# A change to a kernel

A Trainium2 kernel in raw Bass. Each change is traced through the code before it is run; then its result is given, and at the end why.

## The inputs

From the reference program:

~~~python
kernel_name = 'mk_seq_preln_d1_jaxref_r4_e22d92'
~~~

The reference program's inputs, by name, type and shape:

~~~text
L0_attn_x: float32 [4, 2048, 256]
L0_attn_mask: int32 [4, 512]
L0_attn_Wq: float32 [256, 256]
L0_attn_bq: float32 [256]
L0_attn_Wk: float32 [256, 256]
L0_attn_bk: float32 [256]
L0_attn_Wv: float32 [256, 256]
L0_attn_bv: float32 [256]
L0_attn_Wo: float32 [256, 256]
L0_attn_bo: float32 [256]
L0_ffn_router_w: float32 [8, 256]
L0_ffn_w1: float32 [8, 512, 256]
L0_ffn_b1: float32 [8, 512]
L0_ffn_w2: float32 [8, 256, 512]
L0_ffn_b2: float32 [8, 256]
~~~

## The kernel

This version passes the check below. Parts that the changes do not touch are left out, as marked.

~~~python
import math
from contextlib import ExitStack
import concourse.bass as bass
from concourse import mybir
F32, F16, BF16 = mybir.dt.float32, mybir.dt.float16, mybir.dt.bfloat16
I32, U32 = mybir.dt.int32, mybir.dt.uint32
ACT = mybir.ActivationFunctionType
ALU = mybir.AluOpType
AX = mybir.AxisListType
P = 128
B, S, D = 4, 2048, 256
H, HD = 16, 16
E, F = 8, 512
T = B * S
C = 128
STEPS = S // C
KC = D // P
VC = HD + 1
HC = H // KC
PAIRS = H // 2
STACK = 3 * 2 * HD
FC = F // P
MT = 256
# ... lines 24 to 34 left out
C_POW, C_LN, C_PAD, C_TOKEN, C_END = 280, 284, 285, 287, 287 + STEPS * B
H_TRI, H_ONES, H_END = 0, 128, 256
B_IDENT, B_MASK, B_BLOCK, B_END = 0, P, P + C, P + C + KC * HC * VC
def constants():
# ... lines 39 to 49 left out
    f[:, C_TOKEN:] = p[:, None] + (C * np.arange(STEPS)[:, None] + S * np.arange(B)).reshape(-1)
# ... lines 51 to 55 left out
    b[:, B_MASK:B_MASK + C] = np.where(p[:, None] <= p, 0.0, -1e30)
    b[:, B_BLOCK:] = np.tile(np.repeat(p[:, None] // HD == np.arange(HC), VC, axis=1), (1, KC))
    return f, h, b
def build(nc, x, wqkvo, bqk, bv, bo, rw, w1, b1, w2, b2, cf, ch, cb, out):
    qk_dram = nc.dram_tensor("qk_parts", (2, 2, 4, P, B * C), F16, kind="Internal").ap()
    xg_dram = nc.dram_tensor("expert_in", (ROWS, ROW), F32, kind="Internal").ap()
    x_steps = x.rearrange("(b i p) d -> i p b d", b=B, p=C)
    out_steps = out[0:T].rearrange("(b i p) d -> i p b d", b=B, p=C)
    with ExitStack() as ctx:
        def sem(name):
            return ctx.enter_context(nc.semaphore(name))
        def sb(name, shape, dt, where=ctx):
            return where.enter_context(nc.sbuf_tensor(name, shape, dt))
        def ps(name):
            return ctx.enter_context(nc.psum_tensor(name, [P, 512], F32))
        w1s = sb("w1s", [P, 2, E * KC, F], F16)
        was = sb("was", [P, 2, 4, KC, D], F16)
        cfs = sb("cfs", [P, C_END], F32)
# ... lines 74 to 79 left out
        att = ExitStack()
        kst = sb("kst", [P, 2, PAIRS, B * C], F16, att)
        qst = sb("qst", [P, 2, PAIRS, 2, B * C], F16, att)
        ahl = sb("ahl", [P, 2, 2, H * C], F16, att)
        vhl = sb("vhl", [P, 2, 2, B, H * VC], F16, att)
        v = sb("v", [P, 2, B, H, VC], F32, att)
        qf = sb("qf", [P, 2, 2, B * C], F32, att)
        kf = sb("kf", [P, 2, B * C], F32, att)
        qkhl = sb("qkhl", [P, 2, 4, B * C], F16, att)
# ... lines 89 to 93 left out
        rws = sb("rws", [P, KC, E], F32, att)
# ... lines 95 to 102 left out
        mv2 = sb("mv2", [P, B, 2], F32, att)
        ve2 = sb("ve2", [P, B], F32, att)
        rs2 = sb("rs2", [P, B], F32, att)
        xn = sb("xn", [P, B, D], F32, att)
        xT = sb("xT", [P, 2, KC, B * C], F16, att)
        et = sb("et", [P, 2, B * C], F32, att)
        lt = sb("lt", [P, 2, B * C], F32, att)
        kn = sb("kn", [P, B, D], F32, att)
        state = sb("state", [P, B, KC, HC * VC], F32, att)
        ut = sb("ut", [P, KC * HC * VC], F32, att)
        rden = sb("rden", [P, 2, H], F32, att)
        at = sb("at", [P, D], F32, att)
# ... lines 115 to 121 stand in the diff
        ixf = sb("ixf", [P, B, 2], F32, att)
        pd = sb("pd", [P, 2, B], F32, att)
        oh = sb("oh", [P, B, 2, E], F32, att)
        cnt = sb("cnt", [P, B, E], F16, att)
        ctmp = sb("ctmp", [P, E], F16, att)
        carry = sb("carry", [P, E], F16, att)
        pos = sb("pos", [P, B, E], F32, att)
        sel = sb("sel", [P, B, 2, E], F32, att)
        slf = sb("slf", [P, 2 * B], F32, att)
        cur = sb("cur", [P, 2, 2 * B], I32, att)
        tiles_f = sb("tiles_f", [P, 3, E], F32, att)
        tiles_i = sb("tiles_i", [P, E], I32, att)
# ... lines 134 to 140 left out
        token_col = xn2[:].bitcast(I32)
# ... lines 142 to 146 left out
        gT = sb("gT", [P, 2, 2, KC * MT], F16, moe)
# ... lines 148 to 150 left out
        either = sb("either", [P, 2, 2], F32, moe)
        row_prob = sb("row_prob", [P, NT, 2], F32, moe)
        row_token = sb("row_token", [P, NT, 2], I32, moe)
        to_token = sb("to_token", [P, 2, 2], I32, moe)
        moe.close()
        pF = [ps("pF0"), ps("pF1")]
        pS = [ps("pS0"), ps("pS1")]
        pO = ps("pO")
        pA = ps("pA")
        pU = ps("pU")
        pR = ps("pR")
        ident = cfs[:, C_IDENT:C_IDENT + P]
# ... lines 163 to 171 stand in the diff
        wsplit_hi = sem("wsplit_hi")
        wsplit_lo = sem("wsplit_lo")
        bias_prep = sem("bias_prep")
        ones_set = sem("ones_set")
        zero_set = sem("zero_set")
        qst_zero = sem("qst_zero")
        pads_set, pads_out = sem("pads_set"), sem("pads_out")
        x_in = sem("x_in")
        ln1_st, ln1_mv, ln1_ve, ln1_rs = sem("ln1_st"), sem("ln1_mv"), sem("ln1_ve"), sem("ln1_rs")
        ln2_st, ln2_mv, ln2_ve, ln2_rs = sem("ln2_st"), sem("ln2_mv"), sem("ln2_ve"), sem("ln2_rs")
        xn_done, xr_in, xr_done = sem("xn_done"), sem("xr_in"), sem("xr_done")
# ... lines 183 to 193 left out
        xn2_done, xn2T_ps, xn2T_done, lg_ps = sem("xn2_done"), sem("xn2T_ps"), sem("xn2T_done"), sem("lg_ps")
        rt = sem("rt")
        top_gap, top_exp = sem("top_gap"), sem("top_exp")
        cnt_done, carry_done, pos_ps = sem("cnt_done"), sem("carry_done"), sem("pos_ps")
        slot_done = sem("slot_done")
        scat_out = [sem("scat_out0"), sem("scat_out1")]
        tot_ps, tail_done, tail_out, tab = sem("tot_ps"), sem("tail_done"), sem("tail_out"), sem("tab")
        TAB = 14
        RT = 11
        def front_of(j, c):
            return 2 * j + c, j + c // 2
# ... lines 205 to 211 stand in the diff
                    body(j, c)
            for c in range(LOOP1, END):
                body(0, c)
        def real(j, c):
            return not isinstance(j, int) or 0 <= c < STEPS
        xg_in = [sem("xg_in0"), sem("xg_in1")]
        w2_in = [sem(f"w2_in{n}") for n in range(E // 2)]
        b2_in, w2_hi, w2_lo = sem("b2_in"), sem("w2_hi"), sem("w2_lo")
        gt_ps, gt_hi, gt_lo, h_ps = sem("gt_ps"), sem("gt_hi"), sem("gt_lo"), sem("h_ps")
        gelu, g_hi, g_lo, y_ps = sem("gelu"), sem("g_hi"), sem("g_lo"), sem("y_ps")
        which, meta, y_biased, y_done = sem("which"), sem("meta"), sem("y_biased"), sem("y_done")
# ... lines 223 to 225 left out
        rows_T = [pR, pF[0]]
        hidden = [pS, [pO, pA]]
        y_bank = [pU, pF[1]]
        def tiles(engine, body, first=-2):
            for c in range(first, 2):
                body(0, c)
            with engine.Fori(0, (NT - 5) // 2) as j:
                for c in (2, 3):
                    body(j, c)
            for c in range(2 + (NT - 5) // 2 * 2, NT):
                body(0, c)
        def is_tile(j, c):
            return not isinstance(j, int) or 0 <= c < NT
        def feature_rows(m, par):
            return qf[:, par, m] if m < 2 else kf[:, m - 2]
        def carry_wait(engine):
            engine.sem_inc(passed[engine.engine], 1)
        block = ctx.enter_context(nc.Block())
# ... lines 244 to 250 stand in the diff
            sp.dma_start(bos[:], bo.partition_broadcast(P)).then_inc(consts_in, 16)
# ... lines 252 to 261 stand in the diff
                if ro:
                    sp.wait_ge(x1_done, 4 * r + 4)
                    sp.dma_start(out_steps[bass.ds(r, 1)].rearrange("i p b d -> p (i b) d"), x1[:]).then_inc(x1_out, 16)
                if fr:
                    par = c % 2
                    sp.dma_start(xr[:, par], x_steps[bass.ds(i, 1)].rearrange("i p b d -> p (i b) d")).then_inc(xr_in, 16)
                    sp.wait_ge(qk_hi, 4 * i + 4)
                    sp.wait_ge(qk_lo, 4 * i + 4)
                    if c >= 2:
                        sp.wait_ge(stack_in[par], 144 * (j + c // 2))
                    sp.dma_start(qk_dram[par].rearrange("h m p n -> p (h m) n"),
# ... lines 273 to 276 left out
                    else:
                        sp.wait_ge(wsplit_lo, 4)
                        sp.wait_ge(qst_zero, 2)
                    rows = qk_dram[par].rearrange("h (t k) p n -> h t (k p) n", t=2)
                    for part in range(3):
# ... lines 282 to 284 left out
                        for e in range(2):
                            r0 = 2 * HD * part + HD * e
                            sp.dma_start(qst[r0:r0 + HD, par, :, e], src[e]).then_inc(stack_in[par], 16)
                if fr and nx:
# ... lines 289 to 296 left out
                if c == STEPS:
                    for n in range(W2Q):
                        sp.wait_ge(*((sc_ps, 16 * STEPS) if n < W2Q // 2 else (o_ps, 4 * STEPS)))
                        sp.dma_start(w2raw[:, n * W2E:(n + 1) * W2E].rearrange("p e f d -> p (e f d)"),
                                     w2[:, n * W2E * FC * D:(n + 1) * W2E * FC * D]).then_inc(w2_in[n], 16)
                    sp.wait_ge(u_ps, 4 * STEPS)
                    sp.dma_start(b2s[:].rearrange("p e d -> p (e d)"), b2.partition_broadcast(P)).then_inc(b2_in, 16)
            iterations(sp, body)
# ... lines 305 to 311 left out
            for n in range(2):
                sp.wait_ge(scat_out[n], 128 * STEPS // 2)
# ... lines 314 to 316 left out
                    return
                row = sp.value_load(table[0:1, 0, bass.ds(t, 1)], min_val=0, max_val=ROWS - MT)
                if c >= 2:
                    sp.wait_ge(gt_ps, t - 1)
                    sp.wait_ge(meta, t - 1)
                sp.dma_start(xg[:, c % 2], xg_dram[bass.ds(row, MT), :].rearrange("(s p) d -> p s d", p=P)).then_inc(xg_in[c % 2], 16)
            tiles(sp, load, 0)
        @block.tensor
        def _(pe):
            def split3(out, lhs, rhs, n, first=True):
                terms = [(a, b_, k) for a, b_ in ((0, 0), (0, 1), (1, 0)) for k in range(n)]
# ... lines 328 to 339 stand in the diff
                    if k == 0:
                        pe.wait_ge(xn_done, 4 * i + 4)
                    if c >= 1:
                        pe.wait_ge(v_done, 2 * i - 1 + k)
                    for b in range(B):
                        mm = nc.tensor.transpose(pF[k][:, b * C:(b + 1) * C], xn[:, b, k * P:(k + 1) * P], ident)
                    mm.then_inc(xT_ps, 1)
                def project(m):
                    if m == 0:
                        pe.wait_ge(xT_lo, 2 * i + 2)
                        if c == 0:
# ... lines 351 to 354 left out
                    split3(pF[m % 2][:], lambda a, k: was[:, a, w, k, k0:k0 + P], lambda a, k: xT[:, a, k], KC).then_inc(qk_ps, 1)
                def values(n):
                    pe.wait_ge(qk_lin, 4 * i + 3 + n)
                    for b in (2 * n, 2 * n + 1):
                        mm = split3(pF[n][:, (b % 2) * D:(b % 2 + 1) * D], lambda a, k: xT[:, a, k, b * C:(b + 1) * C],
                                    lambda a, k: was[:, a, 2, k], KC)
                    mm.then_inc(v_ps, 1)
                def k_rows(n):
# ... lines 363 to 368 left out
                    for b in (2 * n, 2 * n + 1):
                        for k in range(KC):
                            c0 = (b % 2) * D + k * P
                            mm = nc.tensor.transpose(pU[:, c0:c0 + P], kf[:, k, b * C:(b + 1) * C], ident)
                    mm.then_inc(kn_ps, 1)
                def scores(b, n):
# ... lines 375 to 379 left out
                    o = pS[n % 2]
                    nc.tensor.matmul(o[:], ident16, mask16, start=True, stop=False, skip_group_check=True)
                    for e in range(2):
                        pr = 2 * n + e
                        mm = nc.tensor.matmul(o[:, e * 2 * C:(e + 1) * 2 * C], kst[0:STACK, sp_, pr, b * C:(b + 1) * C],
                                              qst[0:STACK, sp_, pr, :, b * C:(b + 1) * C], start=False, stop=(e == 1),
                                              skip_group_check=True)
                    mm.then_inc(sc_ps, 1)
                def attend(b):
# ... lines 389 to 395 left out
                    for k in range(KC):
                        nc.tensor.matmul(pO[:, k * HC * VC:(k + 1) * HC * VC], qf[:, sp_, k, b * C:(b + 1) * C], state[:, b, k],
# ... lines 398 to 400 left out
                    for h in range(H):
                        for a, b_ in ((0, 0), (0, 1), (1, 0)):
                            mm = nc.tensor.matmul(pO[:, h * VC:(h + 1) * VC], ahl[:, b % 2, a, h * C:(h + 1) * C],
                                                  vhl[:, sp_, b_, b, h * VC:(h + 1) * VC], start=False,
                                                  stop=(h == H - 1 and a == 1), skip_group_check=True)
                    mm.then_inc(o_ps, 1)
# ... lines 407 to 409 left out
                    for k in range(KC):
                        mm = nc.tensor.matmul(pU[:, k * HC * VC:(k + 1) * HC * VC], kn[:, b, k * P:(k + 1) * P],
                                              v[:, sp_, b, k * HC:(k + 1) * HC].rearrange("p h c -> p (h c)"), start=True, stop=True)
                    mm.then_inc(u_ps, 1)
                def out_transpose(s, b):
                    g = 4 * s + b
                    pe.wait_ge(at_done, g + 1)
                    for k in range(KC):
                        mm = nc.tensor.transpose(pA[:, k * C:(k + 1) * C], at[:, k * P:(k + 1) * P], ident)
                    mm.then_inc(aT_ps, 1)
                def out_project(s, b):
                    g = 4 * s + b
                    pe.wait_ge(aT_lo, g + 1)
                    if not (first_s and b == 0):
                        pe.wait_ge(x1_done, g)
# ... lines 425 to 442 stand in the diff
                    pe.wait_ge(cnt_done, q + 1)
                    if c != 3:
                        pe.wait_ge(carry_done, q)
                    else:
                        pe.wait_ge(zero_set, 2)
                    o = pR[:, POS:POS + B * E]
                    nc.tensor.matmul(o, chs[:, H_TRI:H_TRI + P], cnt[:].rearrange("p b e -> p (b e)"), start=True, stop=False,
                                     skip_group_check=True)
                    for d in range(1, B):
                        nc.tensor.matmul(o[:, d * E:], chs[:, H_ONES:H_ONES + P],
                                         cnt[:, 0:B - d].rearrange("p b e -> p (b e)"), start=False, stop=False,
                                         skip_group_check=True)
                    nc.tensor.matmul(o, chs[:, H_ONES:H_ONES + P], carry[:].unsqueeze(1).to_broadcast([P, B, E]), start=False,
                                     stop=True, skip_group_check=True).then_inc(pos_ps, 1)
                if fr:
                    x_transposes(0)
                    x_transposes(1)
                if bk:
                    scores(0, 0)
                    k_rows(0)
                if ro:
                    out_transpose(r, 3)
                if bk:
# ... lines 466 to 471 stand in the diff
                    scores(0, 2)
                if ro:
                    out_project(r, 3)
                if fr:
                    project(1)
                if bk:
                    scores(0, 3)
                    k_rows(1)
                    scores(1, 0)
                if fr:
                    project(2)
                if bk:
                    attend(0)
                    scores(1, 1)
                if fr:
                    project(3)
                if bk:
                    out_transpose(s, 0)
                    scores(1, 2)
                if ro:
                    route_transpose(0)
                if bk:
                    scores(1, 3)
                    out_project(s, 0)
                if ro:
                    route_logits(0)
                    route_transpose(1)
# ... lines 499 to 502 left out
                if ro:
                    route_logits(1)
                    route_transpose(2)
                if fr:
                    values(0)
# ... lines 508 to 510 left out
                if ro:
                    route_logits(2)
                    route_transpose(3)
                if bk:
                    scores(2, 3)
                    out_project(s, 1)
                    scores(3, 0)
                    attend(2)
                    scores(3, 1)
                if ro:
                    route_logits(3)
                if bk:
                    out_transpose(s, 2)
                    scores(3, 2)
                    out_project(s, 2)
                    scores(3, 3)
                if fr:
# ... lines 528 to 533 stand in the diff
            pe.wait_ge(slot_done, STEPS)
            nc.tensor.matmul(pR[:, 0:E], chs[:, H_ONES:H_ONES + P], carry[:], start=True, stop=True).then_inc(tot_ps, 1)
            def tile(j, c):
                t, th = front_of(j, c)
                def hidden_layer():
                    p1 = (c + 1) % 2
                    e = pe.value_load(table[0:1, 1, bass.ds(t + 1, 1)], min_val=0, max_val=E - 1)
                    pe.wait_ge(gt_lo, t + 2)
                    if c == -1:
                        pe.wait_ge(w1_lo, E * KC)
                    if c + 1 >= 2:
                        pe.wait_ge(gelu, 4 * t)
                    for f in range(FC):
                        mm = split3(hidden[p1][f // 2][:, (f % 2) * MT:(f % 2 + 1) * MT],
                                    lambda a, k: w1s[:, a, bass.ds(e * KC + k, 1), f * P:(f + 1) * P].rearrange("p e f -> p (e f)"),
                                    lambda a, k: gT[:, p1, a, k * MT:(k + 1) * MT], KC)
                        if f % 2:
                            mm.then_inc(h_ps, 1)
                def turn():
# ... lines 553 to 555 left out
                    for k in range(KC):
                        for s in range(MT // P):
                            mm = nc.tensor.transpose(rows_T[c % 2][:, k * MT + s * P:k * MT + (s + 1) * P],
                                                     xg[:, c % 2, s, k * P:(k + 1) * P], ident)
                    mm.then_inc(gt_ps, 1)
                def second_layer():
# ... lines 562 to 567 left out
                    for s in range(MT // P):
                        mm = split3(y_bank[c % 2][:, s * D:(s + 1) * D], lambda a, f: ghl[:, c % 2, a, f, s * P:(s + 1) * P],
                                    lambda a, f: w2s[:, a, bass.ds(e, 1), f].rearrange("p e d -> p (e d)"), FC)
                    mm.then_inc(y_ps, 1)
# ... lines 572 to 574 left out
                    turn()
                if is_tile(j, c):
                    second_layer()
            pe.wait_ge(tab, TAB)
            tiles(pe, tile)
        @block.scalar
        def _(act):
            raw = kst[:].bitcast(F32).rearrange("p a b c -> p (a b c)")[:, 0:4 * KC * D]
            act.dma_start(raw.rearrange("p (w n) -> p w n", w=4 * KC),
                          wqkvo.rearrange("w (k p) n -> p (w k) n", p=P)).then_inc(raw_in, 16)
            act.dma_start(cbs[:], cb).then_inc(consts_in, 16)
            act.wait_ge(raw_in, 16)
# ... lines 587 to 599 stand in the diff
                    if c >= 2:
                        act.wait_ge(u_ps, 4 * s)
                    nc.scalar.activation(kn[:, 2 * n:2 * n + 2].rearrange("p b d -> p (b d)"), pU[:], ACT.Copy).then_inc(kn_done, 1)
                def score_hi(b, n):
                    g = 16 * s + 4 * b + n
                    act.wait_ge(sc_ps, g + 1)
                    if n == 0 and not (c == 1 and b < 2):
                        act.wait_ge(o_ps, 4 * s + b - 1)
                    nc.scalar.activation(ahl[:, b % 2, 0, n * 4 * C:(n + 1) * 4 * C], pS[n % 2][:], ACT.Relu).then_inc(sc_hi, 1)
                def x_hi(k):
                    act.wait_ge(xT_ps, 2 * i + k + 1)
                    if c >= 1:
                        act.wait_ge(v_ps, 2 * i)
                    nc.scalar.activation(xT[:, 0, k], pF[k][:], ACT.Copy).then_inc(xT_hi, 1)
                def feature_in(m):
# ... lines 615 to 618 left out
                    nc.scalar.activation(e_, pF[m % 2][:], ACT.Relu, bias=negb[:, m:m + 1], scale=-1.0 / WS).then_inc(qk_neg, 1)
                    nc.scalar.activation(l_, pF[m % 2][:], ACT.Relu, bias=linb[:, m:m + 1], scale=QS / WS).then_inc(qk_lin, 1)
                def feature_exp(m):
                    e_ = et[:, m % 2]
                    act.wait_ge(qk_neg, 8 * i + 2 * m + 1)
                    nc.scalar.activation(e_, e_, ACT.Exp, bias=cfs[:, C_LN:C_LN + 1], scale=-1.0).then_inc(qk_neg, 1)
                def feature(m):
                    feature_in(m)
                    feature_exp(m)
                def qk_high(m):
                    act.wait_ge(qk_f, 4 * i + m + 1)
                    if c >= 1:
                        act.wait_ge(qk_out, 16 * i)
                    nc.scalar.activation(qkhl[:, 0, m], feature_rows(m, par), ACT.Copy).then_inc(qk_hi, 1)
                def v_high():
                    act.wait_ge(v_done, 2 * i + 2)
                    if c >= 2:
                        act.wait_ge(o_ps, 4 * (i - 1))
                    nc.scalar.activation(vhl[:, par, 0].rearrange("p b n -> p (b n)"),
                                         v[:, par].rearrange("p b h c -> p (b h c)"), ACT.Copy).then_inc(v_hi, 1)
# ... lines 639 to 647 stand in the diff
                    nc.scalar.activation(aT[:, 0].rearrange("p k n -> p (k n)"), pA[:, 0:KC * C], ACT.Copy).then_inc(aT_hi, 1)
                def w1_high():
                    act.wait_ge(w1_in, 16 * i + 16)
                    nc.scalar.activation(w1s[:, 0, bass.ds(i, 1)].rearrange("p i f -> p (i f)"), w1raw[:], ACT.Copy,
                                         scale=WS).then_inc(w1_hi, 1)
                if fr:
                    x_hi(0)
                    x_hi(1)
                if bk:
                    score_hi(0, 0)
# ... lines 658 to 671 stand in the diff
                if bk:
                    score_hi(0, 2)
                if fr:
                    feature(1)
                if bk:
                    score_hi(0, 3)
                    kn_rows(1)
                if fr:
                    qk_high(0)
                if bk:
                    score_hi(1, 0)
                if fr:
                    feature(2)
                    qk_high(1)
                if bk:
                    score_hi(1, 1)
                if bk:
                    out_hi(s, 0)
                if fr:
# ... lines 691 to 700 stand in the diff
                    qk_high(2)
                if ro:
                    row_copy(1)
                if bk:
                    score_hi(2, 0)
                if fr:
                    qk_high(3)
                if bk:
                    score_hi(2, 1)
                if ro:
                    row_copy(2)
# ... lines 712 to 714 left out
                if ro:
                    row_copy(3)
# ... lines 717 to 724 left out
                if fr:
                    v_high()
            def w2_high(n):
                act.wait_ge(w2_in[n], 16)
                nc.scalar.activation(w2s[:, 0, n * W2E:(n + 1) * W2E].rearrange("p e f d -> p (e f d)"),
                                     w2raw[:, n * W2E:(n + 1) * W2E].rearrange("p e f d -> p (e f d)"), ACT.Copy,
                                     scale=WS).then_inc(w2_hi, 1)
            iterations(act, body)
            for n in range(2, W2Q):
                w2_high(n)
            def tile(j, c):
# ... lines 736 to 745 left out
                if is_tile(j, c + 2):
# ... lines 747 to 749 left out
                    nc.scalar.activation(gT[:, c % 2, 0], rows_T[c % 2][:], ACT.Copy).then_inc(gt_hi, 1)
                if is_tile(j, c + 1):
# ... lines 752 to 754 left out
                    nc.scalar.activation(ghl[:, p1, 0].rearrange("p f n -> p (f n)"), g[:, p1].rearrange("p f n -> p (f n)"),
                                         ACT.Copy).then_inc(g_hi, 1)
# ... lines 757 to 759 left out
        def _(dve):
# ... lines 761 to 773 left out
                dve.wait_ge(x1_done, 4 * s + b + 1)
                V.bn_stats(st2[:, b], x1[:, b]).then_inc(ln2_st, 1)
            def norm1_stats(i, c):
                dve.wait_ge(x_in, 16 * i + 16)
                for b in range(B):
                    V.bn_stats(st1[:, b], xs[:, b]).then_inc(ln1_st, 1)
                norm_moments(i, st1, mv1, ve1, (ln1_st, ln1_mv, ln1_ve))
            def norm1_apply(i, c, half):
                if half == 0:
                    dve.wait_ge(ln1_rs, i + 1)
                    if c >= 1:
# ... lines 785 to 796 stand in the diff
                    cols = slice(n * 4 * C, (n + 1) * 4 * C)
                    V.scalar_tensor_tensor(ahl[:, b % 2, 1, cols], pS[n % 2][:], 0.0, ahl[:, b % 2, 0, cols], ALU.max,
                                           ALU.subtract).then_inc(sc_lo, 1)
                def x_lo(k):
                    dve.wait_ge(xT_hi, 2 * i + k + 1)
                    V.tensor_tensor(xT[:, 1, k], pF[k][:], xT[:, 0, k], ALU.subtract).then_inc(xT_lo, 1)
                def norm2_apply():
                    dve.wait_ge(ln2_rs, r + 1)
                    if c >= 4:
                        dve.wait_ge(scat_out[rp], 128 * rh)
                    for b in range(B):
                        V.tensor_scalar(xn2[:, rp, b, 0:D], x1[:, b], mv2[:, b, 0:1], rs2[:, b:b + 1], ALU.subtract,
                                        ALU.mult).then_inc(xn2_done, 1)
# ... lines 810 to 821 left out
                def state_part(b):
# ... lines 823 to 826 left out
                    V.tensor_tensor(ut[:], pU[:, 0:KC * HC * VC], block_mask, ALU.mult).then_inc(ut_done, 1)
                def out_lo(s, b):
                    g = 4 * s + b
                    dve.wait_ge(aT_hi, g + 1)
                    V.tensor_tensor(aT[:, 1].rearrange("p k n -> p (k n)"), pA[:, 0:KC * C], aT[:, 0].rearrange("p k n -> p (k n)"),
                                    ALU.subtract).then_inc(aT_lo, 1)
                def residual(s, b, buffer):
                    g = 4 * s + b
                    dve.wait_ge(wo_ps, g + 1)
                    if b == 0:
                        dve.wait_ge(xr_done, s + 1)
                        if c >= 2:
                            dve.wait_ge(x1_out, 16 * s)
                            dve.wait_ge(xn2_done, 4 * s)
                    V.scalar_tensor_tensor(x1[:, b], pA[:, D:2 * D], 1.0 / WS, xr[:, buffer, b], ALU.mult, ALU.add).then_inc(x1_done, 1)
                    stats2(s, b)
                def values(n):
                    dve.wait_ge(v_ps, 2 * i + 1 + n)
                    if c >= 2 and n == 0:
                        dve.wait_ge(u_ps, 4 * (i - 1))
                    V.scalar_tensor_tensor(v[:, par, 2 * n:2 * n + 2, :, 0:HD],
                                           pF[n][:].rearrange("p (b h c) -> p b h c", b=2, h=H), 1.0 / WS,
                                           bvs[:].rearrange("p (h c) -> p h c", h=H).unsqueeze(1).to_broadcast([P, 2, H, HD]),
                                           ALU.mult, ALU.add).then_inc(v_done, 1)
# ... lines 851 to 855 left out
                def router():
                    links[0] = 0
                    dve.wait_ge(lg_ps, 4 * r + 4)
                    link(r, V.tensor_copy(lg[:].rearrange("p b e -> p (b e)"), pR[:, LOGITS:LOGITS + B * E]))
# ... lines 860 to 869 left out
                    link(r, V.tensor_tensor(oh[:].rearrange("p b t e -> p (b t) e"),
                                            cfs[:, C_IOTA8:C_IOTA8 + E].unsqueeze(1).to_broadcast([P, 2 * B, E]),
                                            ixf[:].rearrange("p b t -> p (b t)").unsqueeze(2).to_broadcast([P, 2 * B, E]), ALU.is_equal))
                    V.tensor_tensor(cnt[:], oh[:, :, 0], oh[:, :, 1], ALU.add).then_inc(cnt_done, 1)
                def row_data():
                    links[0] = 5
                    V.tensor_copy(token_col[:, qp, :, TOKEN], cfs[:, bass.ds(q * B + C_TOKEN, B)])
                    V.tensor_copy(xn2[:, qp, :, FIRST], ixf[:, :, 0])
# ... lines 878 to 880 left out
                    V.tensor_copy(xn2[:, qp, :, PROB1], pd[:, 0])
                    V.tensor_tensor(xn2[:, qp, :, PROB2], pd[:, 0], pd[:, 1], ALU.mult)
                def router_slots():
                    dve.wait_ge(pos_ps, q + 1)
                    caps = cfs[:, C_CAPS:C_CAPS + E].unsqueeze(1).to_broadcast([P, B, E])
                    link(q, V.tensor_tensor(pos[:], pR[:, POS:POS + B * E].rearrange("p (b e) -> p b e", b=B), caps, ALU.add))
# ... lines 887 to 890 left out
                    V.tensor_copy(cur[:, qp], slf[:]).then_inc(slot_done, 1)
# ... lines 892 to 899 left out
                if fr:
# ... lines 901 to 904 left out
                if ro:
# ... lines 906 to 908 left out
                if sc:
# ... lines 910 to 913 left out
                if ro:
# ... lines 915 to 922 left out
                if ro:
                    norm2_apply()
                if c == STEPS + 1:
# ... lines 926 to 930 left out
                if fr:
# ... lines 932 to 936 left out
                if nx:
# ... lines 938 to 943 left out
                if fr:
                    values(0)
# ... lines 946 to 949 left out
                    residual(s, 1, sp_)
                    score_lo(3, 0)
                if nx:
                    norm1_apply(i + 1, c + 1, 0)
                if bk:
                    attention(2)
                    state_part(2)
                    score_lo(3, 1)
                    out_lo(s, 2)
                    score_lo(3, 2)
                    residual(s, 2, sp_)
# ... lines 961 to 970 stand in the diff
                if c == 0:
# ... lines 972 to 977 stand in the diff
            raw = kst[:].bitcast(F32).rearrange("p a b c -> p (a b c)")[:, 0:4 * KC * D].rearrange("p (w k n) -> p w k n", w=4, k=KC)
            for half in range(2):
                norm1_apply(0, 0, half)
            for w in range(4):
                dve.wait_ge(wsplit_hi, w + 1)
                V.scalar_tensor_tensor(was[:, 1, w], raw[:, w], WS, was[:, 0, w], ALU.mult, ALU.subtract).then_inc(wsplit_lo, 1)
            V.memset(pads[:].rearrange("p s d -> p (s d)"), 0.0)
            def w2_low(n):
                dve.wait_ge(w2_hi, n + 1)
                lot = lambda x: x.rearrange("p e f d -> p (e f d)")
                V.scalar_tensor_tensor(lot(w2s[:, 1, n * W2E:(n + 1) * W2E]), lot(w2raw[:, n * W2E:(n + 1) * W2E]), WS,
                                       lot(w2s[:, 0, n * W2E:(n + 1) * W2E]), ALU.mult, ALU.subtract).then_inc(w2_lo, 1)
            iterations(dve, body)
# ... lines 991 to 996 left out
            caps = cfs[:, C_CAPS:C_CAPS + E]
            chain(V.tensor_copy(tiles_f[:, 0], pR[:, 0:E]))
# ... lines 999 to 1003 left out
            chain(V.tensor_tensor(upto, mine.unsqueeze(1).to_broadcast([P, E, E]),
                                  cfs[:, C_TRI8:C_TRI8 + E * E].rearrange("p (a b) -> p a b", a=E), ALU.mult))
            chain(V.tensor_reduce(tiles_f[:, 2], upto, AX.X, ALU.add))
            number = cfs[:, C_TILES:C_TILES + NT]
# ... lines 1008 to 1045 left out
                    dve.wait_ge(y_ps, t + 1)
                    if c == 0:
                        dve.wait_ge(b2_in, 16)
                    if c >= 2:
                        dve.wait_ge(added, 32 * (t - 1))
                    V.scalar_tensor_tensor(yt[:, c % 2], y_bank[c % 2][:].rearrange("p (s d) -> p s d", s=2), 1.0 / WS,
                                           b2s[:, bass.ds(e, 1)].to_broadcast([P, 2, D]), ALU.mult, ALU.add).then_inc(y_biased, 1)
                    dve.wait_ge(y_biased, t + 1)
                    for s in range(MT // P):
                        weight = row_prob[:, bass.ds(t, 1), s:s + 1].rearrange("p t s -> p (t s)")
                        V.tensor_scalar(yt[:, c % 2, s], yt[:, c % 2, s], weight, None, ALU.mult).then_inc(y_done, 1)
            tiles(dve, tile)
# ... lines 1058 to 1078 stand in the diff
                    pool.wait_ge(qk_lin, 4 * i + m + 1)
                    if c >= 2 and m == 0:
                        pool.wait_ge(o_ps, 4 * (i - 1))
                    if c >= 1 and m == 2:
                        pool.wait_ge(kn_ps, 2 * i)
                    G.tensor_tensor(feature_rows(m, par), et[:, m % 2], lt[:, m % 2], ALU.add).then_inc(qk_f, 1)
                def low(m):
                    pool.wait_ge(qk_hi, 4 * i + m + 1)
                    G.tensor_tensor(qkhl[:, 1, m], feature_rows(m, par), qkhl[:, 0, m], ALU.subtract).then_inc(qk_lo, 1)
                def state_add(b):
                    g = 4 * s + b
                    pool.wait_ge(ut_done, g + 1)
                    pool.wait_ge(o_ps, g + 1)
                    sb_ = state[:, b].rearrange("p k n -> p (k n)")
                    G.tensor_tensor(sb_, sb_, ut[:], ALU.add).then_inc(state_new, 1)
                def scatter(b):
                    if b == 0:
                        pool.wait_ge(slot_done, q + 1)
                        carry_wait(pool)
                    for t in range(2):
                        G.indirect_dma_start(xg_dram, bass.IndirectOffsetOnAxis(ap=cur[:, qp, 2 * b + t:2 * b + t + 1], axis=0),
                                             xn2[:, qp, b], None).then_inc(scat_out[qp], 16)
                def v_low():
                    pool.wait_ge(v_hi, i + 1)
                    G.tensor_tensor(vhl[:, par, 1].rearrange("p b n -> p (b n)"), v[:, par].rearrange("p b h c -> p (b h c)"),
                                    vhl[:, par, 0].rearrange("p b n -> p (b n)"), ALU.subtract).then_inc(v_lo, 1)
                if fr:
                    feature(0)
                if ro:
                    rstd(r, ve2, rs2, ln2_ve, ln2_rs)
                if fr:
# ... lines 1110 to 1115 left out
                if fr:
# ... lines 1117 to 1119 left out
                if nx:
                    rstd(i + 1, ve1, rs1, ln1_ve, ln1_rs)
                if sc:
# ... lines 1123 to 1125 left out
                if sc:
                    scatter(1)
                if fr:
                    add_bo(i, c)
                if sc:
                    scatter(2)
                if bk:
                    state_add(2)
                if sc:
                    scatter(3)
                if fr:
                    v_low()
# ... lines 1138 to 1143 stand in the diff
                if not is_tile(j, c):
                    return
                if c == 0:
                    pool.wait_ge(x1_out, 16 * STEPS)
                    pool.wait_ge(pads_out, 16 * (E + 1))
                else:
                    pool.wait_ge(added, 32 * t)
                pool.wait_ge(meta, t + 1)
                G.tensor_copy(to_token[:, c % 2], row_token[:, bass.ds(t, 1)].rearrange("p t s -> p (t s)")).then_inc(token_copy, 1)
                pool.wait_ge(token_copy, t + 1)
                pool.wait_ge(y_done, 2 * t + 2)
                carry_wait(pool)
                for s in range(MT // P):
                    G.indirect_dma_start(out, bass.IndirectOffsetOnAxis(ap=to_token[:, c % 2, s:s + 1], axis=0), yt[:, c % 2, s],
# ... lines 1158 to 1161 left out
def kernel(**inputs):
# ... lines 1163 to 1167 left out
    data = {
# ... lines 1169 to 1174 left out
        "w1": a["w1"].reshape(E, F, KC, P).transpose(3, 0, 2, 1).reshape(P, E * KC * F),
# ... lines 1176 to 1178 left out
        "cf": f,
# ... lines 1180 to 1191 left out
~~~

## The check

Each version is built for the chip and then run in the instruction-level simulator with its race detector on. The run must end, and the outputs must be finite and agree with the reference within bounds. A version can fail by a data race, a semaphore race, a deadlock, NaN or inf, wrong values, a read of memory that it has not written, or a refusal by the build. The simulator fills memory that was never written with NaN and refuses most reads of bytes that still belong to an earlier tile.

## Change 1, to the kernel above

~~~diff
--- before.py
+++ after.py
@@ -115,7 +115,7 @@
         aT = sb("aT", [P, 2, KC, C], F16, att)
         x1 = sb("x1", [P, B, D], F32, att)
         xn2 = sb("xn2", [P, 2, B, ROW], F32, att)
-        xn2T = sb("xn2T", [P, KC, C], F32, att)
+        xn2T = sb("xn2T", [P, 2, KC, C], F32, att)
         lg = sb("lg", [P, B, E], F32, att)
         mx = sb("mx", [P, B, 8], F32, att)
         ix = sb("ix", [P, B, 8], U32, att)
@@ -163,9 +163,11 @@
         block_mask = cbs[:, B_BLOCK:B_END]
         ident16 = cbs[:, B_IDENT:B_IDENT + P]
         mask16 = cbs[:, B_MASK:B_MASK + C].unsqueeze(1).to_broadcast([P, 4, C])
+        route_bank = lambda c, b: [pR, pS[0], pS[1], pF[0]][b] if c == STEPS + 1 else pR
         LOGITS, POS = KC * C, KC * C + B * E
         consts_in = sem("consts_in")
-        CONSTS = 16 * 8
+        cf_in = sem("cf_in")
+        CONSTS = 16 * 7
         passed = {nc.vector.engine: sem("passed_dve"), nc.gpsimd.engine: sem("passed_pool")}
         raw_in = sem("raw_in")
         w1_in, w1_hi, w1_lo = sem("w1_in"), sem("w1_hi"), sem("w1_lo")
@@ -205,7 +207,10 @@
         LOOP0, LOOP1 = 5, 15
         END = STEPS + 3
         def iterations(engine, body):
-            for c in range(LOOP0):
+            body(0, 0)
+            body(0, 1, back=False)
+            body(0, 1, front=False)
+            for c in range(2, LOOP0):
                 body(0, c)
             with engine.Fori(0, (LOOP1 - LOOP0) // 2) as j:
                 for c in (LOOP0, LOOP0 + 1):
@@ -244,7 +249,7 @@
         @block.sync
         def _(sp):
             sp.dma_start(xs[:], x_steps[0]).then_inc(x_in, 16)
-            sp.dma_start(cfs[:], cf).then_inc(consts_in, 16)
+            sp.dma_start(cfs[:], cf).then_inc(cf_in, 16)
             sp.dma_start(bqks[:], bqk).then_inc(consts_in, 16)
             sp.dma_start(chs[:], ch).then_inc(consts_in, 16)
             sp.dma_start(bvs[:], bv.partition_broadcast(P)).then_inc(consts_in, 16)
@@ -252,10 +257,10 @@
             sp.dma_start(rws[:], rw.rearrange("(k p) e -> p k e", p=P)).then_inc(consts_in, 16)
             sp.dma_start(b1s[:], b1).then_inc(consts_in, 16)
             sp.dma_start(w1raw[:], w1[:, 0:F]).then_inc(w1_in, 16)
-            def body(j, c):
+            def body(j, c, front=True, back=True):
                 i, _ = front_of(j, c)
                 r, _ = front_of(j, c - 2)
-                fr, ro, nx = real(j, c), real(j, c - 2), real(j, c + 1)
+                fr, ro, nx = front and real(j, c), real(j, c - 2), front and real(j, c + 1)
                 if nx:
                     sp.wait_ge(xn_done, 4 * i + 4)
                     sp.dma_start(xs[:], x_steps[bass.ds(i + 1, 1)].rearrange("i p b d -> p (i b) d")).then_inc(x_in, 16)
@@ -328,12 +333,12 @@
                 for t, (a, b_, k) in enumerate(terms):
                     mm = nc.tensor.matmul(out, lhs(a, k), rhs(b_, k), start=(t == 0), stop=(t == len(terms) - 1))
                 return mm
-            def body(j, c):
+            def body(j, c, front=True, back=True):
                 i, _ = front_of(j, c)
                 s, _ = front_of(j, c - 1)
                 r, _ = front_of(j, c - 2)
                 q, _ = front_of(j, c - 3)
-                fr, bk, ro, sc = real(j, c), real(j, c - 1), real(j, c - 2), real(j, c - 3)
+                fr, bk, ro, sc = front and real(j, c), back and real(j, c - 1), real(j, c - 2), real(j, c - 3)
                 par, sp_ = c % 2, (c - 1) % 2
                 first_s, first_r = c == 1, c == 2
                 def x_transposes(k):
@@ -425,18 +430,17 @@
                     split3(pA[:, D:2 * D], lambda a, k: aT[:, a, k], lambda a, k: was[:, a, 3, k], KC).then_inc(wo_ps, 1)
                 def route_transpose(b):
                     g = 4 * r + b
-                    if b == 0:
-                        pe.wait_ge(xn2_done, 4 * r + 4)
-                        if not first_r:
-                            pe.wait_ge(slot_done, r)
+                    pe.wait_ge(xn2_done, g + 1)
+                    if b == 0 and not first_r:
+                        pe.wait_ge(slot_done, r)
                     for k in range(KC):
-                        mm = nc.tensor.transpose(pR[:, k * C:(k + 1) * C], xn2[:, c % 2, b, k * P:(k + 1) * P], ident)
+                        mm = nc.tensor.transpose(route_bank(c, b)[:, k * C:(k + 1) * C], xn2[:, c % 2, b, k * P:(k + 1) * P], ident)
                     mm.then_inc(xn2T_ps, 1)
                 def route_logits(b):
                     g = 4 * r + b
                     pe.wait_ge(xn2T_done, g + 1)
                     for k in range(KC):
-                        mm = nc.tensor.matmul(pR[:, LOGITS + b * E:LOGITS + (b + 1) * E], xn2T[:, k], rws[:, k],
+                        mm = nc.tensor.matmul(pR[:, LOGITS + b * E:LOGITS + (b + 1) * E], xn2T[:, b % 2, k], rws[:, k],
                                               start=(k == 0), stop=(k == KC - 1))
                     mm.then_inc(lg_ps, 1)
                 def route_positions():
@@ -466,6 +470,13 @@
                     scores(0, 1)
                 if sc:
                     route_positions()
+                if c == STEPS + 1:
+                    out_project(r, 3)
+                    for b in range(B):
+                        route_transpose(b)
+                    for b in range(B):
+                        route_logits(b)
+                    return
                 if fr:
                     project(0)
                 if bk:
@@ -528,6 +539,7 @@
                     values(1)
                 if bk:
                     attend(3)
+            pe.wait_ge(cf_in, 16)
             pe.wait_ge(consts_in, CONSTS)
             iterations(pe, body)
             pe.wait_ge(carry_done, STEPS)
@@ -587,13 +599,14 @@
             for w in range(4):
                 nc.scalar.activation(was[:, 0, w], raw.rearrange("p (w k n) -> p w k n", w=4, k=KC)[:, w], ACT.Copy,
                                      scale=WS).then_inc(wsplit_hi, 1)
+            act.wait_ge(cf_in, 16)
             act.wait_ge(consts_in, CONSTS)
-            def body(j, c):
+            def body(j, c, front=True, back=True):
                 i, _ = front_of(j, c)
                 s, _ = front_of(j, c - 1)
                 r, _ = front_of(j, c - 2)
                 q, _ = front_of(j, c - 3)
-                fr, bk, ro, sc = real(j, c), real(j, c - 1), real(j, c - 2), real(j, c - 3)
+                fr, bk, ro, sc = front and real(j, c), back and real(j, c - 1), real(j, c - 2), real(j, c - 3)
                 par = c % 2
                 def kn_rows(n):
                     act.wait_ge(kn_ps, 2 * s + 1 + n)
@@ -639,9 +652,10 @@
                 def row_copy(b):
                     g = 4 * r + b
                     act.wait_ge(xn2T_ps, g + 1)
-                    if not (c == 2 and b == 0):
-                        act.wait_ge(lg_ps, g)
-                    nc.scalar.activation(xn2T[:].rearrange("p k n -> p (k n)"), pR[:, 0:KC * C], ACT.Copy).then_inc(xn2T_done, 1)
+                    if not (c == 2 and b < 2):
+                        act.wait_ge(lg_ps, g - 1)
+                    nc.scalar.activation(xn2T[:, b % 2].rearrange("p k n -> p (k n)"), route_bank(c, b)[:, 0:KC * C],
+                                         ACT.Copy).then_inc(xn2T_done, 1)
                 def out_hi(s, b):
                     g = 4 * s + b
                     act.wait_ge(aT_ps, g + 1)
@@ -658,14 +672,14 @@
                     kn_rows(0)
                 if ro:
                     out_hi(r, 3)
-                if c == STEPS + 1:
-                    w2_high(0)
-                    w2_high(1)
                 if bk:
                     score_hi(0, 1)
                 if sc:
                     act.wait_ge(top_gap, q + 1)
                     nc.scalar.activation(pd[:, 1], pd[:, 0], ACT.Exp).then_inc(top_exp, 1)
+                if c == STEPS + 1:
+                    w2_high(0)
+                    w2_high(1)
                 if fr:
                     w1_high()
                     feature(0)
@@ -691,10 +705,10 @@
                     feature_in(3)
                 if bk:
                     score_hi(1, 2)
+                if ro:
+                    row_copy(0)
                 if fr:
                     feature_exp(3)
-                if ro:
-                    row_copy(0)
                 if bk:
                     score_hi(1, 3)
                 if fr:
@@ -785,12 +799,13 @@
                         dve.wait_ge(xT_ps, 2 * i)
                 for b in (2 * half, 2 * half + 1):
                     V.tensor_scalar(xn[:, b], xs[:, b], mv1[:, b, 0:1], rs1[:, b:b + 1], ALU.subtract, ALU.mult).then_inc(xn_done, 1)
-            def body(j, c):
+            def body(j, c, front=True, back=True):
                 i, _ = front_of(j, c)
                 s, _ = front_of(j, c - 1)
                 r, rh = front_of(j, c - 2)
                 q, qh = front_of(j, c - 3)
-                fr, bk, ro, nx, sc = real(j, c), real(j, c - 1), real(j, c - 2), real(j, c + 1), real(j, c - 3)
+                fr, bk, ro, sc = front and real(j, c), back and real(j, c - 1), real(j, c - 2), real(j, c - 3)
+                nx = front and real(j, c + 1)
                 par, sp_, rp, qp = c % 2, (c - 1) % 2, c % 2, (c - 3) % 2
                 def score_lo(b, n):
                     dve.wait_ge(sc_hi, 16 * s + 4 * b + n + 1)
@@ -961,10 +976,10 @@
                     score_lo(3, 3)
                 if nx:
                     norm1_apply(i + 1, c + 1, 1)
+                if fr:
+                    values(1)
                 if ro:
                     router()
-                if fr:
-                    values(1)
                 if bk:
                     attention(3)
                     state_part(3)
@@ -972,6 +987,7 @@
                     for n in range(2):
                         V.tensor_copy(pads[:].bitcast(I32)[:, n, TOKEN:TOKEN + 1], cfs[:, C_PAD + n:C_PAD + n + 1]).then_inc(pads_set, 1)
             norm1_stats(0, 0)
+            dve.wait_ge(cf_in, 16)
             dve.wait_ge(consts_in, CONSTS)
             V.tensor_scalar(negb[:], bqks[:], -1.0, None, ALU.mult).then_inc(bias_prep, 1)
             V.tensor_scalar(linb[:], bqks[:], QS, None, ALU.mult).then_inc(bias_prep, 1)
@@ -1058,21 +1074,20 @@
         @block.gpsimd
         def _(pool):
             G = nc.gpsimd
-            for hf in range(2):
-                G.memset(qst[:, hf].bitcast(F32).rearrange("p a b c -> p (a b c)"), 0.0).then_inc(qst_zero, 1)
-            pool.wait_ge(consts_in, CONSTS)
+            pool.wait_ge(cf_in, 16)
             def rstd(i, ve, rs, made, done):
                 pool.wait_ge(made, i + 1)
                 G.tensor_tensor(rs[:], ve[:], cfs[:, C_POW:C_POW + B], ALU.pow).then_inc(done, 1)
             def add_bo(i, c):
                 pool.wait_ge(xr_in, 16 * i + 16)
                 G.tensor_tensor(xr[:, c % 2], xr[:, c % 2], bos[:].unsqueeze(1).to_broadcast([P, B, D]), ALU.add).then_inc(xr_done, 1)
-            def body(j, c):
+            def body(j, c, front=True, back=True):
                 i, _ = front_of(j, c)
                 s, _ = front_of(j, c - 1)
                 r, _ = front_of(j, c - 2)
                 q, qh = front_of(j, c - 3)
-                fr, bk, ro, nx, sc = real(j, c), real(j, c - 1), real(j, c - 2), real(j, c + 1), real(j, c - 3)
+                fr, bk, ro, sc = front and real(j, c), back and real(j, c - 1), real(j, c - 2), real(j, c - 3)
+                nx = front and real(j, c + 1)
                 par, sp_, qp = c % 2, (c - 1) % 2, (c - 3) % 2
                 def feature(m):
                     pool.wait_ge(qk_neg, 8 * i + 2 * m + 2)
@@ -1138,6 +1153,9 @@
                 if bk:
                     state_add(3)
             rstd(0, ve1, rs1, ln1_ve, ln1_rs)
+            for hf in range(2):
+                G.memset(qst[:, hf].bitcast(F32).rearrange("p a b c -> p (a b c)"), 0.0).then_inc(qst_zero, 1)
+            pool.wait_ge(consts_in, CONSTS)
             iterations(pool, body)
             def tile(j, c):
                 t, _ = front_of(j, c)
~~~

### Trace

1. The diff in order.
- `xn2T` becomes `[P, 2, KC, C]` F32: 1 KiB more per partition, and later `att` buffers shift.
- `route_bank` gives pR, pS[0], pS[1], pF[0] at c == STEPS + 1, else pR.
- `cf_in` takes the `cfs` DMA; `CONSTS` goes from 128 to 112.
- `iterations` runs c = 0, then c = 1 front only, c = 1 back only, then 2..4 before the loop.
- SP: `cfs` DMA on `cf_in`; `body` gains `front`, `back`.
- PE: the same flags; `route_transpose` waits `xn2_done` per b; `xn2T[:, b % 2]`; an early path with `return` at c = 17; a `cf_in` wait.
- ACT: flags; `cf_in`; `row_copy` waits `lg_ps` g - 1; `w2_high(0)`, `w2_high(1)` after the Exp; `row_copy(0)` before `feature_exp(3)`.
- DVE: flags; `values(1)` before `router()`; `cf_in`.
- Pool: `cf_in` wait, first `rstd`, then the `qst` memsets, then the `CONSTS` wait.

2. Constants. `consts_in` now receives bqk, ch, bv, bo, rw, b1 on SP and cb on ACT: 7 × 16 = 112, matching `CONSTS`. `cf_in` has one DMA and every waiter asks for the full 16. The early Pool `rstd(0, ...)` reads `ve1` behind `made` and `cfs` behind `cf_in`. The `qst` memsets still precede any stack DMA, since SP has `sp.wait_ge(qst_zero, 2)`.

3. `xn2T` with two halves. `row_copy(b)` for global g rewrites the half that logits g - 2 read; that matmul raises `lg_ps` to g - 1, the value waited for. At c = 2, b = 0 and 1 have no earlier reader and skip the wait. In a middle trip PE issues `route_logits(b)` before `route_transpose(b + 1)`, and the logits wait for `xn2T_done` g + 1, so pR has been copied out first.

4. `route_transpose` per b. Each b reads only `xn2[:, c % 2, b]`; `norm2_apply` raises `xn2_done` once per b in order, so g + 1 covers it. For b = 0, `slot_done` r still guards pR against the reader of the previous positions.

5. The c = 17 path. fr and bk are false (17 and 16 are outside 0..15), ro has r = 15, sc has q = 14. Are pS and pF[0] free? The last scores were read for s = 15 at c = 16. `attend(3)` consumes the `ahl` halves made from them; its waits are left out. pF[0] was last filled by `values(0)` for i = 15 and its result feeds `v` and `vhl`, which `attend` at c = 16 reads. The logits for b go to pR only after `row_copy(0)`, while ACT is then on other banks. Nothing printed makes this path collide.

6. ACT at c = 17: the Exp waits `top_gap` 15, which belongs to the previous router step. `w2_high` waits for `w2_in`, issued by SP at c = 16 after `sc_ps` 256 for the first chunks. The move forms no new cycle in the printed lines; the DVE lines around c = 17 are left out.

7. The split of c = 1. In the old order front and back of c = 1 were interleaved. Now every engine queues the whole front of i = 1 before the back of s = 0. Does a front wait need a back increment? `j = 0, c = 1` gives i = 1, s = 0. Pool's feature has
`if c >= 1 and m == 2: pool.wait_ge(kn_ps, 2 * i)`, that is `kn_ps` >= 2. It protects the single-buffered `kf`, from which `k_rows` of step 0 reads.

8. Who raises `kn_ps`? Only `k_rows(n)`, `mm.then_inc(kn_ps, 1)`, called under `if bk:` as `k_rows(0)` after `scores(0, 0)` and `k_rows(1)` after `scores(0, 3)`. At c = 0 bk is false (c - 1 = -1), and in `body(0, 1, back=False)` it is false too. So during the front of c = 1 `kn_ps` is 0, and reaches 2 only when PE issues `k_rows(1)` in the back call.

9. Can PE get there? PE's front work: `x_transposes(0)`, `x_transposes(1)`, `project(0..3)` and `values(0)`, `values(1)`. `values(n)` waits `qk_lin` 4·1 + 3 + n = 7, then 8. ACT makes these in `feature_in(2)` and `feature_in(3)`, both ahead of `qk_high(2)` in the front. The `et`/`lt` slots for m = 3 need only Pool's feature(1), though the wait itself is in lines left out. So PE can leave the front, and the Pool wait alone is not yet fatal.

10. ACT's front continues with `qk_high(2)`: `act.wait_ge(qk_f, 4 * i + m + 1)` = 7. `qk_f` stands at 4 from i = 0 plus 2 from features 0 and 1, so 6. The seventh is Pool's feature(2) at i = 1, blocked on `kn_ps` >= 2. ACT therefore stops there and cannot reach `score_hi(0, 0)` or `kn_rows(0)`, which are queued in the later `front=False` call.

11. PE's back for s = 0: the stack for step 0 was loaded by SP at c = 0, so `scores(0, 0)`, `k_rows(0)` (`kn_ps` = 1) and `scores(0, 1)` can issue. `scores(0, 2)` writes pS[0] again (`o = pS[n % 2]`), still unread by `score_hi(0, 0)`. The wait in `scores` is among lines left out; any ordering of that overwrite needs ACT's `sc_hi`, and `score_lo(0, 0)` on DVE waits `sc_hi` 1 as well. Then `k_rows(1)` rewrites pU, which `kn_rows(0)` on ACT must read first; that wait is hidden too. Either ordering stops PE before `kn_ps` = 2.

12. The cycle closes: ACT `qk_high(2)` waits for Pool feature(2); Pool waits for PE `k_rows(1)`; PE waits for ACT `score_hi(0, 0)` and `kn_rows(0)`; these are behind `qk_high(2)` in ACT's in-order queue. In the old interleaving, `kn_rows(0)`, the four `score_hi(0, n)` and `kn_rows(1)` all came before `feature(2)`, so it did not exist. SP also stops, at `qk_hi` 8, and can help nobody.

13. Remaining hunks. DVE `values(1)` before `router()` waits `v_ps`, which PE raises without needing this step's router. `row_copy(0)` before `feature_exp(3)` needs `xn2T_ps`, issued by PE before `values(0)`. The `xn2T` growth is 1 KiB; the aliasing with the later buffers cannot be formed from the printed lines.

14. Weighing. The split of c = 1 gives a circular wait at the second step, on every schedule, long before the new c = 17 path is reached. It rests on printed waits on Pool and ACT, and on PE being held by at least one of the two bank guards whose lines are omitted but whose reads are printed. The expected result is a hang with `kn_ps` at 1 and `qk_f` at 6.

Verdict before the run: it deadlocks (chance of passing: 4 in 100).

### Result

The version deadlocked.

~~~text
DeadlockException: Deadlock detected!
simulate(): machine quiescent with 41 timeline(s) still parked — deadlock:
  core 0 I-6059: parked on SemWait { wait: SyncWait { sync_type: semaphore, id: 134, ant_name: Some("qk_f"), wait_mode: sem_ge_imm, wait_value: Some(7), wait_reg: None }, receive_overhead_ns: 4 }
  core 0 I-731: parked on SemWait { wait: SyncWait { sync_type: semaphore, id: 148, ant_name: Some("sc_lo"), wait_mode: sem_ge_imm, wait_value: Some(1), wait_reg: None }, receive_overhead_ns: 29 }
  core 0 I-752
~~~

## Trying a fix

Steps 7 to 12 found this: `qk_f` 7 is ACT's `qk_high(2)`, and `sc_lo` 1 likely a PE bank guard; the list is cut. A repair must queue the back's `kn_ps` producer around Pool's `feature(2)`; rejoining c = 1 does so without a second `kf`.

~~~diff
--- before.py
+++ after.py
@@ -208,8 +208,5 @@
         END = STEPS + 3
         def iterations(engine, body):
-            body(0, 0)
-            body(0, 1, back=False)
-            body(0, 1, front=False)
-            for c in range(2, LOOP0):
+            for c in range(LOOP0):
                 body(0, c)
             with engine.Fori(0, (LOOP1 - LOOP0) // 2) as j:
~~~

With one interleaved call for c = 1, `kn_rows(0)`, the four `score_hi(0, n)` and `kn_rows(1)` precede `feature(2)` on ACT, so `kn_ps` can reach 2 and Pool can raise `qk_f` to 7. No count or buffer changes. The hang may have hidden a later fault: the banks borrowed at c = 17, the moved `w2_high` calls, or the shift from the larger `xn2T`. The printed waits support each, but left-out lines keep some doubt. Chance of passing: 80 in 100.

The patched version passed the check.

The pass confirms that rejoining the c = 1 call cures the hang, and that no second fault lay behind it in this check; it was not run on a chip. The patch gives up the split of that step; the other hunks stay, none tested alone. The "must" before the patch was too strict: with a second `kf`, Pool's `kn_ps` wait could ask for one step less. Moving only `k_rows` and `kn_rows` into the front call may be another place to mend. The waits of `k_rows` are left out. That a PE bank guard was parked on `sc_lo` is a guess at left-out lines, and was marked likely.

## Why change 1 failed

The rule, from the code and the message, is that an in-order engine cannot pass a wait whose increment depends on its own later work. Before the change, interleaving protected these waits: `k_rows` and `kn_rows` came before the third feature. The Trainium skill's PSUM page makes ScalarE's queue strict FIFO, and its page on debugging hangs lists unsatisfiable waits as a cause. A chip would hang too; not run.

The trace in hindsight. The verdict before the run was right. Steps 7, 8, 10 and 12 decided it, and they hold. Step 11 rested on left-out lines of `scores` and `k_rows` and offered two possible holds for PE. The printed `sc_lo` wait for 1 supports the first, through DVE, likely at `scores(0, 2)`; the second, on pU, was not needed. Step 9 also leaned on unseen waits. Step 14's `kn_ps` at 1 is not printed by the message. Steps 5 and 6 left the c = 17 path partly unseen; the patched version keeps that path and passed.

To carry over. When an interleaved software-pipeline step is split into a front call and a back call, list every wait in the first call that needs an increment queued in the second, direct or through another engine. Such a wait is not fatal by itself, as step 9 noted for Pool's. Follow what the increment itself waits for: it deadlocks when that chain leads back to work queued behind a wait already in the chain.
